# A change to a kernel

A Trainium2 kernel in Tile. Each change is traced through the code before it is run; then its result is given, and at the end why.

## The inputs

From the reference program:

~~~python
kernel_name = 'mk_adaln_attn_ffn_d2_seqx_r4_903e4a'
~~~

The reference program's inputs, by name, type and shape:

~~~text
x: float32 [8, 512, 256]
cond_1024: float32 [8, 256]
L0_cond_weight: float32 [1, 256, 256, 1]
L0_attn_adj_rows: int32 [32768]
L0_attn_adj_cols: int32 [32768]
L0_attn_adj_vals: float32 [32768]
L0_attn_wq: float32 [256, 64]
L0_attn_wk: float32 [256, 64]
L0_attn_wv_w: float32 [256, 256]
L0_attn_wv_b: float32 [256]
L0_attn_qkv_w: float32 [256, 1536]
L0_attn_out_w: float32 [512, 256]
L0_attn_out_b: float32 [256]
L0_attn_conv_w: float32 [8, 1, 33, 1]
L0_cond2_Wx: float32 [256, 1024]
L0_cond2_Wh: float32 [256, 1024]
L0_cond2_b: float32 [1024]
L0_ffn_Wq: float32 [256, 1024]
L0_ffn_bq: float32 [1024]
L0_ffn_Wk: float32 [256, 1024]
L0_ffn_bk: float32 [1024]
L0_ffn_Wv: float32 [256, 1024]
L0_ffn_bv: float32 [1024]
L0_ffn_Wr: float32 [256, 16]
L0_ffn_br: float32 [16]
L0_ffn_Wo: float32 [256, 256]
L0_ffn_bo: float32 [256]
L1_cond_base_up: float32 [256, 256]
L1_cond_base_down: float32 [256, 256]
L1_cond_ln_gamma: float32 [256]
L1_cond_ln_beta: float32 [256]
L1_cond_W1: float32 [256, 256]
L1_cond_bias1: float32 [256]
L1_cond_W2: float32 [256, 8192]
L1_cond_bias2: float32 [8192]
L1_attn_norm_weight: float32 [256]
L1_attn_w_qkv: float32 [3072, 256]
L1_attn_w_out: float32 [256, 1024]
L1_attn_persist_mem: float32 [16, 4, 64]
L1_cond2_Wx: float32 [256, 256]
L1_cond2_Wh: float32 [256, 256]
L1_cond2_b: float32 [256]
L1_ffn_gate_w: float32 [256, 16]
L1_ffn_gate_b: float32 [16]
L1_ffn_shared_wg: float32 [256, 128]
L1_ffn_shared_wu: float32 [256, 128]
L1_ffn_shared_wd: float32 [128, 256]
L1_ffn_experts_wg: float32 [16, 256, 128]
L1_ffn_experts_wu: float32 [16, 256, 128]
L1_ffn_experts_wd: float32 [16, 128, 256]
~~~

## The kernel

This version passes the check below. Parts that the changes do not touch are left out, as marked.

~~~python
from contextlib import ExitStack
import numpy as np
import concourse.bass as bass
import concourse.tile as tile
from concourse import mybir
from concourse.masks import make_causal_mask, make_identity
F32 = mybir.dt.float32
I32 = mybir.dt.int32
U32 = mybir.dt.uint32
AF = mybir.ActivationFunctionType
ALU = mybir.AluOpType
AX = mybir.AxisListType
PSUM = bass.MemoryType.PSUM
DRAM = bass.MemoryType.DRAM
P = 128
B = 8
S = 512
D = 256
# ... lines 19 to 25 stand in the diff
        nc = self.nc
        c = es.enter_context(tc.tile_pool(name="const", bufs=1))
        self.ident = c.tile([P, P], F32, name="ident")
        make_identity(nc, self.ident)
        self.ones = c.tile([P, P], F32, name="ones")
        nc.vector.memset(self.ones, 1.0)
        self.cols = c.tile([P, 10], F32, name="cols")
        nc.sync.dma_start(out=self.cols, in_=inp["cols"])
        self.cond = c.tile([B, D], F32, name="cond")
        nc.sync.dma_start(out=self.cond, in_=inp["cond"])
        self.condT = c.tile([P, 2, B], F32, name="condT")
        condp = c.tile([B, D], F32, name="condp")
        nc.sync.dma_start(out=condp, in_=inp["cond_p"])
        self.h0T = c.tile([P, 2, B], F32, name="h0T")
        self.xT = c.tile([P, 2, B, S], F32, name="xT")
        with tc.tile_pool(name="c_ps", bufs=1, space=PSUM) as ps:
            pt = ps.tile([P, 2, B], F32, name="pt")
            for k in range(2):
                nc.tensor.transpose(pt[:, k, :], self.cond[:, k * P : (k + 1) * P], self.ident[:B, :B])
            nc.vector.tensor_copy(self.condT, pt)
            ph = ps.tile([P, 2, B], F32, name="ph")
            for k in range(2):
                nc.tensor.transpose(ph[:, k, :], condp[:, k * P : (k + 1) * P], self.ident[:B, :B])
            nc.vector.tensor_copy(self.h0T, ph)
    def pool(self, es, name, bufs=1, space=None):
        if space is None:
            return es.enter_context(self.tc.tile_pool(name=name, bufs=bufs))
        return es.enter_context(self.tc.tile_pool(name=name, bufs=bufs, space=space))
def bcast_rows(ap, parts, dims, offset=0):
    return bass.AP(ap.tensor, ap.offset + offset, [[0, parts]] + [list(d) for d in dims])
# ... lines 56 to 59 left out
def nystrom(K, dr, denseT, xgT):
    nc, inp = K.nc, K.inp
    ident, ones = K.ident, K.ones
    mm = nc.tensor.matmul
    H, PR, M = 8, 4, 64
    with ExitStack() as es:
        npool = K.pool(es, "n")
        big = K.pool(es, "n_big", 7)
        sp = K.pool(es, "n_s", 2)
# ... lines 69 to 83 left out
        for hh in range(2):
            r = slice(hh * 64, hh * 64 + 64)
            for pr in range(PR):
                nc.gpsimd.tensor_copy(eyes[r, pr, :], ident[r, r])
# ... lines 88 to 97 left out
        for b in range(B):
            nc.vector.tensor_reduce(
                pooled.rearrange("p c (b m) -> p c b m", b=B)[:, :, b, :],
                denseT[:, :, b, :].rearrange("p c (m l) -> p c m l", l=8),
                AX.X,
                ALU.add,
            )
        qlT = big.tile([P, PR, S], F32, name="qlT", tag="big")
        klT = big.tile([P, PR, S], F32, name="klT", tag="big")
# ... lines 107 to 112 left out
        a2 = big.tile([P, PR, B, M], F32, name="a2", tag="big")
# ... lines 114 to 116 left out
        for pr in range(PR):
# ... lines 118 to 122 left out
            nc.vector.tensor_reduce(st2[:, pr, :], p2, AX.X, ALU.max)
            nc.vector.tensor_tensor(a2[:, pr], p2, st2[:, pr, :].unsqueeze(2).to_broadcast([P, B, M]), ALU.subtract)
            nc.scalar.activation(a2[:, pr], a2[:, pr], AF.Exp)
            nc.vector.tensor_reduce(s2[:, pr], a2[:, pr], AX.X, ALU.add)
            nc.vector.reciprocal(s2[:, pr], s2[:, pr])
            nc.vector.tensor_tensor(a2[:, pr], a2[:, pr], s2[:, pr].unsqueeze(2).to_broadcast([P, B, M]), ALU.mult)
            nc.vector.tensor_reduce(s2[:, pr], a2[:, pr], AX.X, ALU.add)
            pc = pq.tile([2, S], F32, name="pc", tag="pq")
            mm(pc, halves, a2[:, pr].rearrange("p b m -> p (b m)"), start=True, stop=True)
            nc.vector.tensor_reduce(cm[:, pr : pr + 1], pc, AX.X, ALU.max)
        nc.vector.tensor_reduce(mx[:, 0:1], s2.rearrange("p r b -> p (r b)"), AX.X, ALU.max)
        nc.vector.tensor_reduce(mx[0:2, 1:2], cm, AX.X, ALU.max)
        pm = pq.tile([1, 2, P], F32, name="pm", tag="pq")
        for i in range(2):
            nc.tensor.transpose(pm[:, i, :], mx[:, i : i + 1], ident)
        m12 = npool.tile([1, 2], F32, name="m12")
        nc.vector.tensor_reduce(m12, pm, AX.X, ALU.max)
# ... lines 140 to 153 left out
        X = npool.tile([P, PR, M], F32, name="X")
        nc.vector.tensor_copy(X, a2[:, :, 0, :])
        pX = pairs(X, eyes, "pX")
        XT = npool.tile([P, PR, M], F32, name="XT")
        nc.scalar.copy(XT, pX)
        Z = zp.tile([P, PR, M], F32, name="Z", tag="Z")
        ZT = zp.tile([P, PR, M], F32, name="ZT", tag="ZT")
        nc.vector.tensor_scalar(Z, XT, rs, None, ALU.mult)
        nc.vector.tensor_scalar(ZT, X, rs, None, ALU.mult)
        for it in range(6):
            py = pairs(XT, Z, "py")
            pyt = pairs(Z, XT, "pyt")
            T = zp.tile([P, PR, M], F32, name="T", tag="T")
            YT = zp.tile([P, PR, M], F32, name="YT", tag="YT")
            nc.vector.scalar_tensor_tensor(T, py, -1.0, eye[:, 0], ALU.mult, ALU.add)
            nc.scalar.copy(YT, pyt)
            for n in (1, 2):
                px = pairs(YT, T, "px")
                T = zp.tile([P, PR, M], F32, name="T", tag="T")
# ... lines 173 to 175 left out
            Z = zp.tile([P, PR, M], F32, name="Z", tag="Z")
# ... lines 177 to 179 left out
        qT = big.tile([P, PR, S], F32, name="qT", tag="big")
        kT = big.tile([P, PR, S], F32, name="kT", tag="big")
# ... lines 182 to 187 left out
        v = big.tile([P, 4, S], F32, name="v", tag="big")
# ... lines 189 to 194 left out
        for pr in range(PR):
# ... lines 196 to 202 left out
            nc.vector.tensor_reduce(nm, p3, AX.X, ALU.max, negate=True)
            nc.scalar.activation(e3, p3, AF.Exp, bias=nm, accum_out=sm)
            nc.vector.reciprocal(sm, sm)
            pt3 = pt_.tile([P, 4, P], F32, name="pt3", tag="pt")
            for c in range(4):
                nc.tensor.transpose(pt3[:, c, :], e3[:, c * P : (c + 1) * P], ident)
# ... lines 209 to 216 left out
        a1T = big.tile([P, PR, S], F32, name="a1T", tag="big")
        for c in range(4):
            a1 = sp.tile([P, PR, 2, M], F32, name="a1")
            mx1 = sp.tile([P, 2, PR], F32, name="mx1")
            for hh in range(2):
# ... lines 222 to 225 left out
                nc.vector.tensor_reduce(mx1[:, hh, :], p1, AX.X, ALU.max)
                nc.vector.tensor_tensor(a1[:, :, hh, :], p1, mx1[:, hh, :].unsqueeze(2).to_broadcast([P, PR, M]), ALU.subtract)
# ... lines 228 to 230 left out
            nc.vector.tensor_reduce(sm1, a1f, AX.X, ALU.add)
            nc.vector.reciprocal(sm1, sm1)
            nc.gpsimd.tensor_tensor(a1f, a1f, sm1.unsqueeze(2).to_broadcast([P, H, M]), ALU.mult)
            pt1 = pt_.tile([P, PR, P], F32, name="pt1", tag="pt")
            for pr in range(PR):
                nc.tensor.transpose(pt1[:, pr, :], a1[:, pr].rearrange("p h m -> p (h m)"), ident)
# ... lines 237 to 240 left out
        oT = big.tile([P, PR, S], F32, name="oT", tag="big")
        for pr in range(PR):
            po = pp.tile([P, S], F32, name="po", tag="po")
            for hh in range(2):
                r = slice(hh * 64, hh * 64 + 64)
                h = 2 * pr + hh
                for j in range(4):
                    lo, hi = max(0, j * P - 16), min(S, j * P + 144)
                    at = lo - (j * P - 16)
                    mm(po[r, lo:hi], v[:, j, h * 64 : h * 64 + 64], toep[:, h, at : at + hi - lo], start=(j == 0), stop=False, skip_group_check=True)
                mm(po[r, :], W2[r, pr, :], a1T[r, pr, :], start=False, stop=True, skip_group_check=True)
            nc.scalar.copy(oT[:, pr, :], po)
        for dc in range(2):
            pg = ps.tile([P, S], F32, name="pg", tag="mm")
            for pr in range(PR):
                mm(pg, outw[:, pr, dc * P : (dc + 1) * P], oT[:, pr, :], start=(pr == 0), stop=(pr == PR - 1))
            nc.vector.tensor_scalar(xgT[:, dc, :], pg, K.cols[:, dc : dc + 1], None, ALU.add)
def modulated(K, denseT):
    nc, inp = K.nc, K.inp
    ident, xT = K.ident, K.xT
    mm = nc.tensor.matmul
    with ExitStack() as es:
        tp = K.pool(es, "a_wt")
        ep = K.pool(es, "a_e", 8)
        sp = K.pool(es, "a_w", 3)
# ... lines 266 to 269 left out
        for b in range(B):
# ... lines 271 to 274 left out
            et.append(t)
# ... lines 276 to 290 left out
        nc.vector.tensor_copy(sel, ident[0:B, 0:B].unsqueeze(2).to_broadcast([B, B, P]))
        for b in range(B):
# ... lines 293 to 297 left out
            for dc in range(2):
                pd = ps.tile([P, 2, D], F32, name="pd", tag="mm")
                for lh in range(2):
                    at = lh * 256 + dc * P
                    for k in range(2):
                        mm(pd[:, lh, :], et[b][:, k, at : at + P], wn[:, k, :], start=(k == 0), stop=(k == 1))
                (nc.scalar.copy if dc else nc.vector.tensor_copy)(denseT[:, dc, b, :].rearrange("p (o lh) -> p lh o", lh=2), pd)
        for b in range(B):
            for dc in range(2):
                pt = ps.tile([P, 2, 2, P], F32, name="pt", tag="mm")
                for k in range(2):
                    for lh in range(2):
                        at = lh * 256 + dc * P
                        nc.tensor.transpose(pt[:, k, lh, :], et[b][:, k, at : at + P], ident)
                nc.scalar.copy(xT[:, dc, b, :].rearrange("p (k i lh) -> p k lh i", k=2, lh=2), pt)
def edge_sums(K, enc0, ps, pq, dr, alpha):
    nc, inp = K.nc, K.inp
    mm = nc.tensor.matmul
    NE = E // P
    with ExitStack() as es:
        xp = K.pool(es, "x")
        sp = K.pool(es, "x_s", 3)
        rows = xp.tile([P, NE], I32, name="rows")
# ... lines 321 to 363 left out
        for c in range(NE):
            nc.gpsimd.indirect_dma_start(
                out=gath[:, c : c + 1],
                out_offset=None,
                in_=sdr[:, :],
                in_offset=bass.IndirectOffsetOnAxis(ap=idx[:, c : c + 1], axis=0),
# ... lines 370 to 372 left out
        GR = 16
        for g in range(NE // GR):
# ... lines 375 to 382 left out
            for c in range(GR):
                at = g * GR + c
# ... lines 385 to 395 left out
        nc.vector.tensor_reduce(nmA, pr, AX.X, ALU.max, negate=True)
# ... lines 397 to 402 left out
    mm = nc.tensor.matmul
# ... lines 404 to 460 left out
    for _ in range(5):
# ... lines 462 to 477 left out
def lstm(K, hT, rest, weights, extra):
    nc, inp = K.nc, K.inp
    ident, xT = K.ident, K.xT
    mm = nc.tensor.matmul
    STT = nc.vector.scalar_tensor_tensor
    XB = GT
    RB = 8
    with ExitStack() as es:
        wp = K.pool(es, "l_w")
        sp = K.pool(es, "l_s", 3)
        rp = K.pool(es, "l_r", 2)
        xp = K.pool(es, "l_xw", 2)
# ... lines 490 to 499 left out
        X = sp.tile([P, 4, 2, B], F32, name="X", tag="X")
        nc.vector.memset(X[:, 3], 0.0)
        def project(t0):
            xw = xp.tile([P, 1024], F32, name="xw", tag="xw")
            px = psx.tile([P, 1024], F32, name="px", tag="px")
            xc = xp.tile([P, 2, P], F32, name="xc", tag="xc")
# ... lines 506 to 524 left out
        for _ in proj:
# ... lines 526 to 528 left out
        ring = None
        seed(0, xw)
        E = mybir.EngineType
        es.enter_context(K.tc.manual_schedule(engines={E.PE, E.Activation, E.DVE}))
        for t in range(S):
            if t % RB == 0:
                last = ring
                ring = rp.tile([P, RB, 2, B], F32, name="ring", tag="ring")
# ... lines 537 to 546 left out
            G = sp.tile([P, 4, 2, 32], F32, name="G", tag="G")
# ... lines 548 to 554 left out
            X = sp.tile([P, 4, 2, B], F32, name="X", tag="X")
# ... lines 556 to 571 left out
        for _ in extra:
            pass
def routed_heads(K, hT, T):
    nc, inp = K.nc, K.inp
    ident, ones, xT = K.ident, K.ones, K.xT
    mm = nc.tensor.matmul
    NH, NA = 16, 4
    with ExitStack() as es:
# ... lines 580 to 584 left out
        sp = K.pool(es, "f_s", 4)
# ... lines 586 to 601 left out
        nc.vector.tensor_reduce(nm, lg, AX.X, ALU.max, negate=True)
# ... lines 603 to 605 left out
        top = wp.tile([B, 8], F32, name="top")
        topi = wp.tile([B, 8], U32, name="topi")
        nc.vector.max(out=top, in_=lg)
        nc.vector.max_index(out=topi, in_max=top, in_values=lg)
# ... lines 610 to 650 left out
        W, Q, V, SM, ET, OT = {}, {}, {}, {}, {}, {}
        def gather(b):
            w = gp.tile([P, 2, NA, 192], F32, name="w", tag="w")
            bs = gp.tile([P, 4, 3], F32, name="bs", tag="bs")
            for k in range(2):
                for s in range(NA):
                    nc.gpsimd.indirect_dma_start(
                        out=w[:, k, s, :],
                        out_offset=None,
                        in_=inp["moh_w"],
                        in_offset=bass.IndirectOffsetOnAxis(ap=wof[:, b, k, s : s + 1], axis=0),
                    )
            for i in range(4):
                nc.gpsimd.indirect_dma_start(
                    out=bs[:, i, :],
                    out_offset=None,
                    in_=inp["moh_b"],
                    in_offset=bass.IndirectOffsetOnAxis(ap=bof[:, b, i : i + 1], axis=0),
# ... lines 669 to 695 left out
        def values(b):
            w = W[b][0]
            v = V[b] = qp.tile([P, 4, NA, 64], F32, name="v", tag="v")
            for cc in range(2):
                pv = pj.tile([P, 2, NA, 64], F32, name="pv", tag="pj")
                for c in range(2):
                    at = (2 * cc + c) * P
# ... lines 703 to 722 left out
        def transposes(b, c):
            sm = SM.pop((b, c))
            ET[b, c] = []
            for a in range(NA):
                pt = ptr.tile([P, 4, P], F32, name="pt", tag="pt")
# ... lines 728 to 746 left out
                px = pj.tile([P, S], F32, name="px", tag="pj")
# ... lines 748 to 784 left out
        self.down = load_kp(nc, wp, inp["base_down"], "down", D)
# ... lines 786 to 805 left out
def adaptive_hidden(K, hT):
    nc, inp = K.nc, K.inp
    mm = nc.tensor.matmul
    with ExitStack() as es:
# ... lines 810 to 821 left out
        nc.vector.tensor_reduce(st[:, 0:1], K.cond, AX.X, ALU.add)
# ... lines 823 to 831 left out
        pt = ps.tile([P, 2, B], F32, name="pt", tag="ps")
        for k in range(2):
            nc.tensor.transpose(pt[:, k, :], xm[:, k * P : (k + 1) * P], K.ident[:B, :B])
        nc.vector.tensor_copy(cT, pt)
# ... lines 836 to 842 left out
    mm = nc.tensor.matmul
    with ExitStack() as es:
        sp = K.pool(es, "d_s", 2)
# ... lines 846 to 860 left out
class Attention:
    def __init__(self, K, T, es):
        self.K, self.T, nc = K, T, K.nc
# ... lines 864 to 869 left out
        self.rp = K.pool(es, "t_r", 3)
# ... lines 871 to 873 left out
        self.sp = K.pool(es, "t_s", 4)
# ... lines 875 to 879 left out
    def bank(self, shape, name):
        return self.pmm.tile(shape, F32, name=name, tag="mm")
    def adapt(self, b):
        K, T, nc, mm = self.K, self.T, self.K.nc, self.K.nc.tensor.matmul
# ... lines 884 to 887 left out
        for dst, base, lhs, rhs in ((Wd, T.down, 2, 3), (Wu, T.up, 1, 0)):
# ... lines 889 to 899 left out
    def residual(self, b):
        K, nc, mm = self.K, self.K.nc, self.K.nc.tensor.matmul
        y = self.yp.tile([P, 2, S], F32, name="y")
        for m in range(2):
            py = self.bank([P, S], "py")
            for k in range(2):
                mm(py, self.Wu[:, k, m * P : (m + 1) * P], self.mid[:, k, :], start=(k == 0), stop=(k == 1))
            nc.vector.tensor_tensor(y[:, m, :], py, K.xT[:, m, b, :], ALU.add)
        self.y = y
    def norm(self, b):
        K, nc, mm, y = self.K, self.K.nc, self.K.nc.tensor.matmul, self.y
# ... lines 911 to 921 left out
    def rotated(self, b, g, i):
        K, T, nc, mm = self.K, self.T, self.K.nc, self.K.nc.tensor.matmul
# ... lines 924 to 928 left out
        A, R = [], []
        for h in range(2):
# ... lines 931 to 933 left out
            a = self.rp.tile([P, S], F32, name="ra", tag="ra")
            r = self.rp.tile([P, S], F32, name="rr", tag="rr")
            nc.vector.tensor_tensor(a, pp, T.cos, ALU.mult)
            nc.vector.tensor_tensor(r, pp, T.sin, ALU.mult)
            A.append(a)
            R.append(r)
        nc.gpsimd.tensor_tensor(t[:, 0, off : off + S], A[0], R[1], ALU.subtract)
        nc.gpsimd.tensor_tensor(t[:, 1, off : off + S], A[1], R[0], ALU.add)
    def values(self, b, g):
        T, nc, mm = self.T, self.K.nc, self.K.nc.tensor.matmul
        v = self.v[b, g] = self.vp.tile([P, 4, D], F32, name="v", tag="v")
        for cc in range(2):
            pv = self.bank([P, 2, D], "pv")
            for i in range(2):
                at = (2 * cc + i) * P
                for k in range(2):
                    mm(pv[:, i, :], self.hn[b][:, k, at : at + P], T.wqkv[:, k, 2048 + g * D : 2048 + (g + 1) * D], start=(k == 0), stop=(k == 1))
            nc.scalar.copy(v[:, 2 * cc : 2 * cc + 2, :], pv)
    def scores(self, b, g, c):
        T, nc, mm = self.T, self.K.nc, self.K.nc.tensor.matmul
# ... lines 954 to 956 left out
        at = slice(c * P, n)
        lo = 4 if c == 3 else 0
        pe = [self.psc.tile([P, S], F32, name="pe", tag="pe") for _ in range(4)]
        for h in range(2):
            for a in range(4):
                r = slice(32 * a, 32 * a + 32)
                mm(pe[a][:, 0 : w - lo], q[r, h, at], k[r, h, lo:w], start=(h == 0), stop=(h == 1))
        sm = [self.mp.tile([P, 4 + S], F32, name="sm", tag="sm") for _ in range(4)]
        nm = self.sp.tile([P, 4], F32, name="nm", tag="nm")
        su = self.sp.tile([P, 4], F32, name="su", tag="su")
        if lo:
            pp = self.bank([P, 4, 4], "ppm")
            for h in range(2):
                mm(pp.rearrange("p a m -> p (a m)"), q[:, h, at], T.pmkd[:, g, h], start=(h == 0), stop=(h == 1))
            first = self.sp.tile([P, 4], F32, name="first", tag="first")
            for a in range(4):
                nc.vector.tensor_scalar(sm[a][:, 0:4], pp[:, a, :], -1.0 / 8.0, None, ALU.mult)
            nc.vector.tensor_reduce(first, pp, AX.X, ALU.max)
            nc.vector.tensor_scalar(first, first, -1.0 / 8.0, None, ALU.mult)
        for a in range(4):
            nc.vector.tensor_tensor_reduce(
                out=sm[a][:, lo:w], in0=pe[a][:, 0 : w - lo], in1=T.mask[:, S - n + lo : 4 + S], scale=-1.0 / 8.0,
                scalar=first[:, a : a + 1] if lo else 3.0e38, op0=ALU.add, op1=ALU.min, accum_out=nm[:, a : a + 1],
# ... lines 980 to 986 left out
        if g == 0:
            self.pme[b, c] = self.sp.tile([P, 16, 4], F32, name="pme", tag=f"pme{c}", bufs=2)
# ... lines 989 to 991 left out
    def transposes(self, b, g, c):
        K, nc = self.K, self.K.nc
        sm = self.sm.pop((b, g, c))
        eT = self.eT[b, g, c] = []
        for a in range(4):
            pt = self.ptr.tile([P, 4, P], F32, name="pt", tag="pt")
            for j in range(c + 1):
                nc.tensor.transpose(pt[:, j, :], sm[a][:, 4 + j * P : 4 + (j + 1) * P], K.ident)
            t = self.ep.tile([P, 4, P], F32, name="eT", tag="eT")
            (nc.scalar.copy if a == 3 else nc.vector.tensor_copy)(t[:, 0 : c + 1, :], pt[:, 0 : c + 1, :])
            eT.append(t)
    def average(self, b, g, c):
        nc, mm = self.K.nc, self.K.nc.tensor.matmul
        eT, v = self.eT.pop((b, g, c)), self.v[b, g]
# ... lines 1006 to 1014 left out
    def output(self, b, dc):
        K, T, nc, mm = self.K, self.T, self.K.nc, self.K.nc.tensor.matmul
        if dc == 0:
            pt = self.bank([64, 4, P], "ptm")
            for c in range(4):
                nc.tensor.transpose(pt[:, c, :], self.pme.pop((b, c)).rearrange("p h m -> p (h m)"), K.ident)
            self.eM = self.yp.tile([64, S], F32, name="eM")
            nc.vector.tensor_copy(self.eM, pt.rearrange("p c q -> p (c q)"))
        o = slice(dc * P, dc * P + P)
        px = self.bank([P, S], "px")
# ... lines 1025 to 1029 left out
def l1_attention(K, T):
    with ExitStack() as es:
        A = Attention(K, T, es)
        A.adapt(0)
        A.residual(0)
        A.norm(0)
        for i in (1, 0):
            A.rotated(0, 0, i)
        A.values(0, 0)
        units = [(b, g, c) for b in range(B) for g in range(4) for c in range(4)]
        for n in range(len(units) + 2):
            if n < len(units):
                b, g, c = units[n]
                A.scores(b, g, c)
                nb, ng = (b, g + 1) if g < 3 else (b + 1, 0)
                if nb < B:
                    if c == 0:
                        A.rotated(nb, ng, 1)
                    elif c == 1:
                        A.rotated(nb, ng, 0)
                    elif c == 2:
                        A.values(nb, ng)
                if c == 3 and g < 3 and b + 1 < B:
                    (A.adapt, A.residual, A.norm)[g](b + 1)
            if 0 < n <= len(units):
                A.transposes(*units[n - 1])
            if n > 1:
                A.average(*units[n - 2])
                b, g, c = units[n - 2]
                if b and g == 0 and c < 2:
                    A.output(b - 1, c)
        for dc in range(2):
            A.output(B - 1, dc)
# ... lines 1063 to 1069 stand in the diff
        K.nc.gpsimd.tensor_copy(xc[:, k].rearrange("p (b t) -> p b t", b=B), K.xT[:, k, :, n * XB : (n + 1) * XB])
    return xc
def rnn_project(K, M):
    for n in range(1, S // XB):
        xc = chunk_x(K, M, n, "xp")
        yield 0
        px = M.psx.tile([P, D], F32, name="px", tag="px")
        for k in range(2):
            K.nc.tensor.matmul(px, xc[:, k], M.wx[:, k, :], start=(k == 0), stop=(k == 1))
            if k == 1:
                M.later(lambda n=n, px=px: K.nc.vector.tensor_tensor(M.xw[:, n, :], px, M.rbias, ALU.add))
            yield 1
def rnn_seed(K, M, t):
    pick = K.ident.rearrange("p (b t) -> p t b", b=B)
    for j in range(4):
        K.nc.tensor.matmul(
            M.pg[t % 2][32 * j : 32 * j + B], pick[:, t % XB, :], M.xw[:, t // XB, 64 * j : 64 * j + 64], start=True, stop=False
        )
def rnn_step(K, M, t):
    nc, mm = K.nc, K.nc.tensor.matmul
    at = t % XB
    if at == 0:
        M.last, M.ring = M.ring, M.rg.tile([P, XB, 2, 32], F32, name="ring", tag="ring")
    pg = M.pg[t % 2]
    for k in range(2):
        hp = K.h0T[:, k, :] if t == 0 else (M.ring[:, at - 1, k, 0:B] if at else M.last[:, XB - 1, k, 0:B])
        for j in range(4):
            mm(pg[32 * j : 32 * j + B], hp, M.wh[:, k, 64 * j : 64 * j + 64], start=False, stop=(k == 1))
    if t + 1 < S:
# ... lines 1099 to 1118 stand in the diff
        xc = chunk_x(K, M, t0 // XB, "xc")
        hk = [hT[:, k].rearrange("p b t -> p (b t)") for k in range(2)]
        yield 0
        yield 0
        po = M.pd.tile([P, D + NE], F32, name="po", tag="pd")
# ... lines 1124 to 1139 stand in the diff
        mm(pw[:, 0], M.wg[:, 1, :], hk[1], start=False, stop=True)
        for k in range(2):
            mm(pw[:, 1], M.wu[:, k, :], hk[k], start=(k == 0), stop=(k == 1))
# ... lines 1143 to 1150 stand in the diff
        later(lambda: nc.vector.tensor_tensor(a, pw[:, 1], a, ALU.mult))
        yield 0
        yield 0
        pd = M.pd.tile([P, D], F32, name="pd", tag="pd")
        mm(pd, a, M.wd, start=True, stop=False)
        yield 1
# ... lines 1157 to 1163 stand in the diff
                acc.rearrange("p (j k r) -> p j k r", j=4, k=2),
                pd.rearrange("p (j k r) -> p j k r", j=4, k=2),
                hr.rearrange("p (k j r) -> p j k r", j=4, k=2),
                ALU.add,
            )
# ... lines 1169 to 1176 stand in the diff
        for i in range(2):
            nc.vector.tensor_tensor(
                oh[i], M.iota.unsqueeze(1).to_broadcast([P, C, NE]), ti[:, :, i : i + 1].to_broadcast([P, C, NE]), ALU.is_equal
            )
        yield 0
        both = rp("both", [C, NE])
        nc.vector.tensor_tensor(both, oh[0], oh[1], ALU.add)
        run, half = rp("run", [C + 1, NE]), rp("half", [C + 1, NE])
        nc.vector.memset(run[:, 0, :], 0.0)
# ... lines 1186 to 1192 stand in the diff
            if d == 2:
                yield 0
        run = src
        yield 0
        pk = M.psx.tile([P, C + 1, NE], F32, name="pk", tag="px")
        mm(pk[:, 0:C, :].rearrange("p c e -> p (c e)"), M.before, both.rearrange("p c e -> p (c e)"), start=True, stop=False)
        mm(pk[:, 0:C, :].rearrange("p c e -> p (c e)"), K.ones, run[:, 0:C, :].rearrange("p c e -> p (c e)"), start=False, stop=True)
        mm(pk[:, C, :], K.ones, run[:, C, :], start=True, stop=True)
        yield 0
        ni, nt, end, base = rp("ni", [NE], I32), rp("nt", [NE]), rp("end", [NE]), rp("base", [NE])
        nc.vector.tensor_scalar(ni, pk[:, C, :], 127.0, None, ALU.add)
        nc.vector.tensor_scalar(ni, ni, 7, None, ALU.arith_shift_right)
        nc.vector.tensor_copy(nt, ni)
        yield 0
        nc.vector.tensor_tensor_scan(end, K.ones[:, 0:NE], nt, 0.0, ALU.mult, ALU.add)
        nc.vector.tensor_tensor(base, end, nt, ALU.subtract)
        nc.vector.tensor_scalar(base, base, float(P), None, ALU.mult)
        yield 0
        rk = rp("rk", [C, NE])
        nc.vector.tensor_tensor(rk, pk[:, 0:C, :], base.unsqueeze(1).to_broadcast([P, C, NE]), ALU.add)
        self.row, rf = rp("row", [C, 2], I32), rp("rf", [C, 2])
        for i in range(2):
            nc.vector.tensor_tensor(oh[i], oh[i], rk, ALU.mult)
            nc.vector.tensor_reduce(rf[:, :, i], oh[i], AX.X, ALU.add)
# ... lines 1217 to 1236 stand in the diff
        yield 0
        nc.vector.tensor_scalar(ex, ex, float(NE - 1), float(P), ALU.min, ALU.mult)
        self.wrow = rp("wrow", [NT], I32)
        nc.vector.tensor_scalar(self.wrow, ex, M.pcol, None, ALU.add)
        rs = rp("rs", [C])
        self.tw = rp("tw", [C, 2])
        nc.vector.tensor_tensor(rs, top[:, :, 0], top[:, :, 1], ALU.add)
        yield 0
# ... lines 1245 to 1259 stand in the diff
            if k == 0:
                T[m] = M.pxt.tile([P, 2, P], F32, name="pt", tag="xt"), M.sp.tile([P, 2, P], F32, name="xT", tag="xT")
            pt, xT = T[m]
            nc.tensor.transpose(pt[:, k, :], X[m][:, k * P : (k + 1) * P], K.ident)
            later(lambda: nc.scalar.copy(xT[:, k, :], pt[:, k, :]))
# ... lines 1265 to 1290 stand in the diff
                nc.sync.dma_start(out=self.ys[m * P : (m + 1) * P, :], in_=y)
# ... lines 1292 to 1302 stand in the diff
                    if m + 1 < NT:
# ... lines 1304 to 1342 stand in the diff
        zero = wp.tile([P, D], F32, name="zero")
        nc.vector.memset(zero, 0.0)
        for i in range(2):
            nc.scalar.dma_start(
                out=M.xs[i].rearrange("(m p) d -> p m d", p=P), in_=zero.unsqueeze(1).to_broadcast([P, M.NT, D])
            )
        M.experts = inp["experts"]
        M.wx = load_kp(nc, wp, inp["rnn_wx"], "wx", 256)
        M.wh = load_kp(nc, wp, inp["rnn_wh"], "wh", 256)
        M.rbias = wp.tile([P, D], F32, name="rbias")
        nc.sync.dma_start(out=M.rbias, in_=inp["rnn_b"].partition_broadcast(P))
        M.wr = load_kp(nc, wp, inp["gate_w"], "wr", 16)
        M.rb = wp.tile([P, 16], F32, name="rb")
        nc.sync.dma_start(out=M.rb, in_=inp["gate_b"].partition_broadcast(P))
        M.wg = load_kp(nc, wp, inp["shared_wg"], "wg", P)
        M.wu = load_kp(nc, wp, inp["shared_wu"], "wu", P)
        M.wd = wp.tile([P, D], F32, name="wd")
        nc.sync.dma_start(out=M.wd, in_=inp["shared_wd"])
        M.iota = wp.tile([P, 16], F32, name="iota")
        M.tile = wp.tile([P, M.NT], F32, name="tile")
        M.pcol = wp.tile([P, 1], F32, name="pcol")
        col = wp.tile([P, P], F32, name="col")
        for t, n, m in ((M.iota, 16, 0), (M.tile, M.NT, 0), (M.pcol, 1, 1), (col, P, 0)):
            nc.gpsimd.iota(t, [[1, n]], base=0, channel_multiplier=m, allow_small_or_imprecise_dtypes=True)
        M.before = wp.tile([P, P], F32, name="before")
        nc.vector.tensor_scalar(M.before, col, M.pcol, None, ALU.is_gt)
        M.out = out
        M.xw = wp.tile([P, S // XB, D], F32, name="xw")
        M.rp = K.pool(es, "m_r", 2)
        M.sp = K.pool(es, "m_s", 4)
        M.wp = K.pool(es, "m_e", 7)
        M.ap = K.pool(es, "m_a", 2)
        M.rg = K.pool(es, "m_rg", 3)
        M.hp = K.pool(es, "m_h", 2)
        M.psx = K.pool(es, "m_px", 1, PSUM)
        psg = K.pool(es, "m_pg", 1, PSUM)
        M.pg = [psg.tile([P, 64], F32, name=f"pg{i}") for i in range(2)]
        for t in M.pg:
            nc.vector.memset(t, 0.0)
        M.pxt = K.pool(es, "m_xt", 1, PSUM)
        M.pgu = K.pool(es, "m_gu", 2, PSUM)
        M.pd = K.pool(es, "m_pd", 2, PSUM)
        M.ring = None
        xc = chunk_x(K, M, 0, "xp")
        px = M.psx.tile([P, D], F32, name="px", tag="px")
        for k in range(2):
            nc.tensor.matmul(px, xc[:, k], M.wx[:, k, :], start=(k == 0), stop=(k == 1))
        nc.vector.tensor_tensor(M.xw[:, 0, :], px, M.rbias, ALU.add)
        due = []
        M.later = due.append
        rnn_seed(K, M, 0)
        E = mybir.EngineType
        def consume():
            now = due[:]
            due.clear()
            for f in now:
                f()
        def advance(queue):
            while queue:
                used = next(queue[0], None)
                if used is not None:
                    return used
                queue.pop(0)
            return 0
# ... lines 1407 to 1440 stand in the diff
    "lstm_wx", "lstm_wh", "lstm_b", "moh_w", "moh_b", "moh_wr", "moh_br", "moh_wo",
    "ada_w1", "ada_w2", "ada_b2", "ln_gamma", "ln_beta", "base_down", "base_upT",
    "w_qkvT", "w_outT", "cos", "sin", "pm_k", "pm_kd", "pm_v",
    "rnn_wx", "rnn_wh", "rnn_b", "gate_w", "gate_b", "shared_wg", "shared_wu", "shared_wd", "experts",
]
def two_layers_kernel(tc, *args):
    inp, out = dict(zip(NAMES, args)), args[-1]
    with ExitStack() as es:
        K = State(tc, inp, es)
        with tc.tile_pool(name="wd", bufs=1, space=DRAM) as dp, ExitStack() as eh:
            wd = dp.tile([B, 8192], F32, name="wd")
            gT = eh.enter_context(tc.tile_pool(name="gT", bufs=1, side="right")).tile([P, 2, B], F32, name="gT")
            el = eh.enter_context(ExitStack())
            def states():
                hp = eh.enter_context(tc.tile_pool(name="hT", bufs=1, side="right"))
                lw = el.enter_context(tc.tile_pool(name="l_w", bufs=1, side="right"))
# ... lines 1457 to 1462 left out
            with ExitStack() as e1:
                T = Layer1(K, e1, wd)
# ... lines 1465 to 1474 left out
def lay_out(i):
# ... lines 1476 to 1482 left out
    def gates(w):
        w = w.reshape(w.shape[:-1] + (4, 4, 64))
        return w[..., [0, 1, 3, 2], :, :].swapaxes(-2, -3).reshape(w.shape[:-3] + (1024,))
    def rank_major(w):
        w = w.reshape(w.shape[:-1] + (4, D, 8)).swapaxes(-1, -2)
        return np.stack([w[..., n, :, F].transpose(1, 2, 0) if n % 2 == 0 and w.ndim > 3 else w[..., n, :, :][..., F] if n % 2 == 0 else w[..., n, :, :] for n in range(4)], -3).reshape(w.shape[:-3] + (-1,))
# ... lines 1489 to 1503 left out
    return dict(
# ... lines 1505 to 1523 left out
        rows=i["L0_attn_adj_rows"],
# ... lines 1525 to 1553 left out
        experts=np.concatenate(
# ... lines 1555 to 1562 left out
def kernel(**inputs):
    import concourse.bacc as _bacc
    from concourse.bass_utils import run_bass_kernel_spmd as _run
# ... lines 1566 to 1568 left out
    for name in NAMES:
        a = np.ascontiguousarray(laid[name])
        arrays[f"in_{name}_dram"] = a
        args.append(nc.dram_tensor(f"in_{name}_dram", a.shape, mybir.dt.from_np(a.dtype), kind="ExternalInput").ap())
    args.append(nc.dram_tensor("out_0_dram", (B, S, D), F32, kind="ExternalOutput").ap())
# ... lines 1574 to 1577 left out
~~~

## The check

Each version is built for the chip and then run in the instruction-level simulator with its race detector on. The run must end, and the outputs must be finite and agree with the reference within bounds. A version can fail by a data race, a semaphore race, a deadlock, NaN or inf, wrong values, a read of memory that it has not written, or a refusal by the build. The simulator fills memory that was never written with NaN and refuses most reads of bytes that still belong to an earlier tile. Tile gives a tile its slot at its first write; tiles of one tag take their slots in the order in which the code first writes them, while other ready work may be reordered; a deadlock over slots is found when the kernel is built.

## Change 1, to the kernel above

~~~diff
--- before.py
+++ after.py
@@ -19,7 +19,6 @@
 E = 32768
 NEG = -1.0e30
 GT = 16
-TB = 128
 class State:
     def __init__(self, tc, inp, es):
         self.tc, self.nc, self.inp = tc, tc.nc, inp
@@ -1063,7 +1062,7 @@
 class Scope:
     pass
 XB = 16
-NB = S // TB
+BLOCKS = (6, 8, 11, 7)
 def chunk_x(K, M, n, tag):
     xc = M.hp.tile([P, 2, P], F32, name=tag, tag=tag)
     for k in range(2):
@@ -1099,20 +1098,26 @@
         rnn_seed(K, M, t + 1)
     h = M.hp.tile([P, 64], F32, name="h", tag="h")
     nc.scalar.activation(h, pg, AF.Tanh)
-    nc.vector.transpose(M.ring[:, at].rearrange("p k b -> p (k b)"), h)
+    M.pace = nc.vector.transpose(M.ring[:, at].rearrange("p k b -> p (k b)"), h)
 class Experts:
     NE = 16
     def __init__(self, K, M, nb):
         self.K, self.M, self.nb = K, M, nb
+        self.C, self.first = BLOCKS[nb], sum(BLOCKS[:nb])
+        self.NT = (2 * P * self.C + self.NE * (P - 1)) // P
         self.xs, self.ys = M.xs[nb % 2], M.ys[nb % 2]
         self.hr, self.acc = [], []
-        self.top, self.topi = self.rp("top", [8, 8]), self.rp("topi", [8, 8], U32)
+        self.top, self.topi = self.rp("top", [self.C, 8]), self.rp("topi", [self.C, 8], U32)
     def rp(self, name, shape, dt=F32):
-        return self.M.rp.tile([P] + shape, dt, name=name, tag=name)
+        most = {self.C: max(BLOCKS), self.C + 1: max(BLOCKS) + 1, self.NT: 2 * max(BLOCKS) + 15}.get(shape[0], shape[0])
+        return self.M.rp.tile([P, most] + shape[1:], dt, name=name, tag=name)[:, 0 : shape[0]]
+    def paced(self, dma):
+        info = mybir.DependencyInfo(mybir.DependencyClass.Sync, mybir.DependencyReason.SCHED_ONLY)
+        self.K.tc.add_manual_dep(dma.ins, self.M.pace.ins.name, info, reason="one at a time")
     def chunk(self, c, ring):
         K, M, NE = self.K, self.M, self.NE
         nc, mm, later = K.nc, K.nc.tensor.matmul, M.later
-        t0 = self.nb * TB + c * XB
+        t0 = (self.first + c) * XB
         hT = M.hp.tile([P, 2, B, XB], F32, name="hT", tag="hT")
         for k in range(2):
             nc.gpsimd.tensor_copy(hT[:, k], ring[:, :, k, 0:B].rearrange("p t b -> p b t"))
@@ -1124,16 +1129,21 @@
         pr, pt = po[:, D:], po[:, 0:D].rearrange("p (k t) -> p k t", k=2)
         for k in range(2):
             mm(pr, hk[k], M.wr[:, k, :], start=(k == 0), stop=(k == 1))
-        for k in range(2):
-            nc.tensor.transpose(pt[:, k, :], hk[k], K.ident)
-        hr = M.ap.tile([P, D], F32, name="hr", tag="hr", bufs=18)
-        self.hr.append(hr)
         rl = M.sp.tile([P, NE], F32, name="rl", tag="rl")
         def logits():
             nc.vector.tensor_tensor(rl, pr, M.rb, ALU.add)
             nc.scalar.activation(rl, rl, AF.Sigmoid)
+        later(logits)
+        yield 1
+        for k in range(2):
+            nc.tensor.transpose(pt[:, k, :], hk[k], K.ident)
+        hr = M.ap.tile([P, D], F32, name="hr", tag="hr", bufs=16)
+        self.hr.append(hr)
+        def turned():
             nc.scalar.copy(hr, po[:, 0:D])
-        later(logits)
+            nc.vector.max(out=self.top[:, c, :], in_=rl)
+            nc.vector.max_index(out=self.topi[:, c, :], in_max=self.top[:, c, :], in_values=rl)
+        later(turned)
         pw = M.pgu.tile([P, 2, P], F32, name="pw", tag="gu")
         mm(pw[:, 0], M.wg[:, 0, :], hk[0], start=True, stop=False)
         yield 1
@@ -1143,8 +1153,6 @@
         a = M.sp.tile([P, P], F32, name="a", tag="a")
         def act():
             nc.scalar.activation(a, pw[:, 0], AF.Sigmoid)
-            nc.vector.max(out=self.top[:, c, :], in_=rl)
-            nc.vector.max_index(out=self.topi[:, c, :], in_max=self.top[:, c, :], in_values=rl)
             nc.vector.tensor_tensor(a, pw[:, 0], a, ALU.mult)
         later(act)
         yield 1
@@ -1157,7 +1165,7 @@
         pj = pd.rearrange("p (j k r) -> p k j r", j=4, k=2)
         for k in range(2):
             mm(pj[:, k], xc[:, k], K.ident, start=False, stop=(k == 1))
-        acc = M.ap.tile([P, D], F32, name="acc", tag="acc", bufs=22)
+        acc = M.ap.tile([P, D], F32, name="acc", tag="acc", bufs=27)
         self.acc.append(acc)
         later(
             lambda: nc.vector.tensor_tensor(
@@ -1169,8 +1177,8 @@
         )
         yield 1
     def rank(self):
-        K, M, NE, NT, rp, top = self.K, self.M, self.NE, self.M.NT, self.rp, self.top
-        nc, mm, C = K.nc, K.nc.tensor.matmul, TB // XB
+        K, M, NE, NT, C, rp, top = self.K, self.M, self.NE, self.NT, self.C, self.rp, self.top
+        nc, mm = K.nc, K.nc.tensor.matmul
         ti = rp("ti", [C, 2])
         nc.vector.tensor_copy(ti, self.topi[:, :, 0:2])
         oh = [rp(f"oh{i}", [C, NE]) for i in range(2)]
@@ -1186,7 +1194,7 @@
         nc.vector.tensor_copy(run[:, 1 : C + 1, :], both)
         yield 0
         src, dst = run, half
-        for d in (1, 2, 4):
+        for d in (1, 2, 4, 8)[: 3 + (C > 8)]:
             nc.vector.tensor_copy(dst[:, 0:d, :], src[:, 0:d, :])
             nc.vector.tensor_tensor(dst[:, d:, :], src[:, d:, :], src[:, 0 : C + 1 - d, :], ALU.add)
             src, dst = dst, src
@@ -1217,20 +1225,9 @@
             if i == 0:
                 yield 0
         nc.vector.tensor_copy(self.row, rf)
-        group = f"scatter{self.nb}"
-        for c in range(C):
-            for i in range(2):
-                w = nc.gpsimd.indirect_dma_start(
-                    out=self.xs[:, :],
-                    out_offset=bass.IndirectOffsetOnAxis(ap=self.row[:, c, i : i + 1], axis=0),
-                    in_=self.hr[c],
-                    in_offset=None,
-                )
-                K.tc.declare_no_dep(w.ins, group=group, reason="rows of their own")
-                K.tc.add_to_no_dep_group(group, w.ins)
         yield 0
-        le = M.rp.tile([P, NT, NE], F32, name="le", tag="le", bufs=1)
-        nc.vector.tensor_tensor(le, end.unsqueeze(1).to_broadcast([P, NT, NE]), M.tile.unsqueeze(2).to_broadcast([P, NT, NE]), ALU.is_le)
+        le = M.rp.tile([P, 2 * max(BLOCKS) + 15, NE], F32, name="le", tag="le", bufs=1)[:, 0:NT]
+        nc.vector.tensor_tensor(le, end.unsqueeze(1).to_broadcast([P, NT, NE]), M.tile[:, 0:NT].unsqueeze(2).to_broadcast([P, NT, NE]), ALU.is_le)
         yield 0
         ex = rp("ex", [NT])
         nc.vector.tensor_reduce(ex, le, AX.X, ALU.add)
@@ -1245,15 +1242,28 @@
         nc.vector.reciprocal(rs, rs)
         nc.vector.tensor_tensor(self.tw, top[:, :, 0:2], rs.unsqueeze(2).to_broadcast([P, C, 2]), ALU.mult)
         yield 0
+        group = f"scatter{self.nb}"
+        for c in range(C):
+            for i in range(2):
+                w = nc.gpsimd.indirect_dma_start(
+                    out=self.xs[:, :],
+                    out_offset=bass.IndirectOffsetOnAxis(ap=self.row[:, c, i : i + 1], axis=0),
+                    in_=self.hr[c],
+                    in_offset=None,
+                )
+                self.paced(w)
+                K.tc.declare_no_dep(w.ins, group=group, reason="rows of their own")
+                K.tc.add_to_no_dep_group(group, w.ins)
+                yield 0
+                yield 0
     def tiles(self):
-        K, M, NT = self.K, self.M, self.M.NT
+        K, M, NT = self.K, self.M, self.NT
         nc, mm, later = K.nc, K.nc.tensor.matmul, M.later
         W, X, G, A, T = {}, {}, {}, {}, {}
         def fetch(m):
             W[m] = M.wp.tile([P, 768], F32, name="w", tag="w")
-            nc.gpsimd.indirect_dma_start(
-                out=W[m], out_offset=None, in_=M.experts, in_offset=bass.IndirectOffsetOnAxis(ap=self.wrow[:, m : m + 1], axis=0)
-            )
+            row = nc.sync.value_load(self.wrow[0:1, m : m + 1], min_val=0, max_val=(self.NE - 1) * P)
+            nc.sync.dma_start(out=W[m], in_=M.experts[bass.ds(row, P), :])
             X[m] = M.sp.tile([P, D], F32, name="x", tag="x")
             nc.sync.dma_start(out=X[m], in_=self.xs[m * P : (m + 1) * P, :])
         def turn(m, k):
@@ -1265,26 +1275,26 @@
             if k == 1:
                 T.pop(m)
                 X[m] = xT
-        def gate(m, k):
-            if k == 0:
+        def gate(m, g):
+            if g == 0:
                 G[m] = M.pgu.tile([P, 2, P], F32, name="pg", tag="gu")
-            mm(G[m].rearrange("p g i -> p (g i)"), X[m][:, k, :], W[m][:, k * D : (k + 1) * D], start=(k == 0), stop=(k == 1))
-            if k == 1:
+            pg = G[m]
+            for k in range(2):
+                mm(pg[:, g], W[m][:, k * D + g * P : k * D + (g + 1) * P], X[m][:, k, :], start=(k == 0), stop=(k == 1))
+            if g == 0:
+                a = A[m] = M.sp.tile([P, P], F32, name="ea", tag="ea")
+                def silu():
+                    nc.scalar.activation(a, pg[:, 0], AF.Sigmoid)
+                    nc.vector.tensor_tensor(a, pg[:, 0], a, ALU.mult)
+                later(silu)
+            else:
                 X.pop(m)
-                later(lambda: act(m, G.pop(m)))
-        def act(m, pg):
-            a = A[m] = M.sp.tile([P, P], F32, name="ea", tag="ea")
-            nc.scalar.activation(a, pg[:, 0, :], AF.Sigmoid)
-            nc.vector.tensor_tensor(a, pg[:, 0, :], a, ALU.mult)
-            nc.vector.tensor_tensor(a, pg[:, 1, :], a, ALU.mult)
-        def back(m):
-            pa = M.pd.tile([P, P], F32, name="pa", tag="pd")
-            nc.tensor.transpose(pa, A.pop(m), K.ident)
-            aT = A[m] = M.sp.tile([P, P], F32, name="aT", tag="aT")
-            later(lambda: nc.vector.tensor_copy(aT, pa))
+                G.pop(m)
+                a = A[m]
+                later(lambda: nc.vector.tensor_tensor(a, pg[:, 1], a, ALU.mult))
         def down(m):
             py = M.pd.tile([P, D], F32, name="py", tag="pd")
-            mm(py, A.pop(m), W.pop(m)[:, 2 * D : 3 * D], start=True, stop=True)
+            M.last = mm(py, A.pop(m), W.pop(m)[:, 2 * D : 3 * D], start=True, stop=True)
             def keep():
                 y = M.sp.tile([P, D], F32, name="y", tag="y")
                 nc.scalar.copy(y, py)
@@ -1292,11 +1302,10 @@
             later(keep)
         for m in range(3):
             fetch(m)
-        yield 1
         for k in range(2):
             turn(0, k)
         yield 1
-        for m in range(NT + 2):
+        for m in range(NT + 1):
             for n in range(3):
                 if n < 2 and m < NT:
                     gate(m, n)
@@ -1304,39 +1313,38 @@
                         turn(m + 1, n)
                     yield 1
                 if n == 2:
-                    if 0 <= m - 2 < NT:
-                        down(m - 2)
-                    if 0 <= m - 1 < NT:
-                        back(m - 1)
+                    if m:
+                        down(m - 1)
                     if m + 3 < NT:
                         fetch(m + 3)
                     yield 1
     def collect(self):
         K, M, nc = self.K, self.M, self.K.nc
-        C, Y = TB // XB, {}
+        C, Y = self.C, {}
         for c in range(C + 2):
-            if c < C:
-                for i in range(2):
+            for i in range(2):
+                if c < C:
                     y = Y[c, i] = M.sp.tile([P, D], F32, name="yg", tag="yg", bufs=6)
-                    nc.gpsimd.indirect_dma_start(
-                        out=y, out_offset=None, in_=self.ys[:, :], in_offset=bass.IndirectOffsetOnAxis(ap=self.row[:, c, i : i + 1], axis=0)
+                    self.paced(
+                        nc.gpsimd.indirect_dma_start(
+                            out=y, out_offset=None, in_=self.ys[:, :], in_offset=bass.IndirectOffsetOnAxis(ap=self.row[:, c, i : i + 1], axis=0)
+                        )
                     )
-            yield 0
-            yield 0
+                    for _ in range(2 if M.left else 0):
+                        yield 0
+                if c > 1:
+                    acc = self.acc[c - 2]
+                    nc.vector.scalar_tensor_tensor(acc, Y.pop((c - 2, i)), self.tw[:, c - 2, i : i + 1], acc, ALU.mult, ALU.add)
+                yield 0
             if c > 1:
-                acc = self.acc[c - 2]
-                for i in range(2):
-                    nc.vector.scalar_tensor_tensor(acc, Y.pop((c - 2, i)), self.tw[:, c - 2, i : i + 1], acc, ALU.mult, ALU.add)
-                    if i == 0:
-                        yield 0
-                t0 = self.nb * TB + (c - 2) * XB
+                t0 = (self.first + c - 2) * XB
                 nc.sync.dma_start(out=M.out[:, t0 : t0 + XB, :], in_=acc)
 def rnn_moe(K, out):
     nc, inp = K.nc, K.inp
     with ExitStack() as es:
         wp = K.pool(es, "m_w")
         M = Scope()
-        M.NT = (2 * B * TB + 16 * (P - 1)) // P
+        M.NT = 2 * max(BLOCKS) + 15
         dr = K.pool(es, "m_dram", 1, DRAM)
         M.xs = [dr.tile([M.NT * P, D], F32, name=f"xs{i}") for i in range(2)]
         M.ys = [dr.tile([M.NT * P, D], F32, name=f"ys{i}") for i in range(2)]
@@ -1407,34 +1415,39 @@
         big, ranks, chunks, gathers = [rnn_project(K, M)], [], [], []
         def ranked(x):
             yield from x.rank()
-            for _ in range(20):
+            for _ in range(4):
                 yield 0
             big.append(tiled(x))
         def tiled(x):
             yield from x.tiles()
             gathers.append(x.collect())
+        def chunk(x, c, ring):
+            yield from x.chunk(c, ring)
+            if c == x.C - 1:
+                ranks.append(ranked(x))
+        M.left = True
+        nb, at = -1, 0
         with K.tc.manual_schedule(engines={E.PE, E.Activation, E.DVE}):
             for t in range(S):
-                at = t % XB
-                if t % TB == 0:
-                    blk = Experts(K, M, t // TB)
+                if t % XB == 0:
+                    if t == XB * sum(BLOCKS[: nb + 1]):
+                        nb += 1
+                        block, at = Experts(K, M, nb), 0
                 rnn_step(K, M, t)
                 consume()
                 advance(ranks)
                 advance(gathers)
                 advance(chunks) or advance(big)
-                if at == XB - 1:
-                    chunks.append(blk.chunk(t % TB // XB, M.ring))
-                    if t % TB == TB - 1:
-                        def late(x=blk, ring=M.ring):
-                            yield from x.chunk(TB // XB - 1, ring)
-                            ranks.append(ranked(x))
-                        chunks[-1] = late()
+                if t % XB == XB - 1:
+                    chunks.append(chunk(block, at, M.ring))
+                    at += 1
             while chunks or ranks or big or gathers:
                 consume()
+                M.left = bool(chunks or ranks or big)
                 advance(ranks)
                 advance(gathers)
-                advance(chunks) or advance(big)
+                if advance(chunks) or advance(big):
+                    M.pace = M.last
             consume()
 NAMES = [
     "x", "cond", "cond_p", "cols", "weightT", "qkv_w", "out_w", "wq", "wk", "wv_w", "conv", "rows", "cols_i", "vals",
~~~

### Trace

1. The diff in order.
 - `TB` goes, and `BLOCKS = (6, 8, 11, 7)` arrives.
 - `rnn_step` keeps its DVE transpose as `M.pace`.
 - `Experts` gets `C`, `first`, `NT`, padded `rp` tiles and `paced`.
 - `chunk` moves the transposes into `po` one slot later, moves `max`/`max_index`, and sets `hr` bufs 18 to 16 and `acc` bufs 22 to 27.
 - `rank` uses a per-block C, adds prefix step 8, slices `le`, and moves the scatters to its end, paced.
 - `fetch` loads a register and does a plain DMA on SP.
 - `gate` produces the transposed product, `back` goes, and `down` stores `M.last`.
 - `collect` is paced.
 - `M.NT` becomes 37. The driver creates blocks at the new boundaries and waits 4 instead of 20 slots after ranking.

2. Shapes. 6+8+11+7 = 32 = 512/16. Per block NT = (256C + 2032)//128 = 2C+15, so 27, 31, 37 and 29, with maximum 37. In `rp`, `most` maps C, C+1 and NT to 11, 12 and 37; NE = 16 equals none of these, so `ni` and `nt` keep 16. The prefix for C = 11 has 12 entries, and steps 1, 2, 4, 8 cover them. For C = 8, entry 8 sums entries 1 to 8, which three steps cover. This closes.

3. Does the new `gate` compute the same product? lhsT is `W[m][:, k*D+g*P : ...]` (d by i) and rhs is `X[m][:, k, :]` (d by token), so `pg[:, g]` is i by token, which is what `down` needs as lhsT. Group g=1 opens with `start=True` in the bank of the finished group g=0. The Trainium skill's PSUM page says that `first_mm` clears bits and not data, so `pg[:,0]` stays readable. Closed.

4. Is `M.last` clobbered? `down` stores an instruction in the name `rnn_step` uses for a ring. At `at == 0`, `M.last, M.ring = M.ring, ...` resets it just before the same step reads it; other steps read `M.ring`. Closed for the recurrence. In the tail `M.pace = M.last` needs an instruction, and step 8 looks at that.

5. SBUF at this stage, in bytes: const 36032, m_w 43456, m_r about 14528, m_s 22784, m_e 21504, m_a 44032, m_rg 12288, m_h 6656, in all about 201280 against about 208 KiB. What is printed fits.

6. `po` now lives over two slots. A chunk yields 0,0,1,1,1,0,0,1,1 and then ends. `big` advances only when the chunk yields 0 or has ended, so no `py` is allocated between the logits and `turned`. With two `pd` slots and two `gu` slots, `pw` and one `pg` fit. Closed.

7. The blocks are now ranked at new times, so which work now overlaps? `big` starts with `rnn_project`, three advances per n: `chunk_x` (yield 0), first `px` matmul (yield 1), second `px` matmul plus `later` add (yield 1). With 31 values of n that is 93 advances. Steps 0 to 15 give 16; each later window of 16 gives 11 (offsets 0, 1, 5, 6, 9 to 15), so advance 93 comes at t = 16+112−1 = 127.
 Block 0 formerly had eight chunks, so its rank began after t = 128 plus a chunk. Now chunk 5 is appended at t = 95, runs from 96, and ends at offset 9, t = 105; the rank's first slice is t = 106. It overlaps the projection by about 20 steps.

8. Row and tile lifetimes elsewhere. Block 0 tiles begin near t = 147, end near 271, and collect ends near 312, before block 2's `row` write (near 418). Block 1 collects until about 478, before block 3's rank in the tail. `acc` 27 reuses `acc` 0 after t = 448. Block 2's tiles start near 471, so `down` has stored a matmul in `M.last` again between 496 and 511. These close.

9. What do the overlapping generators share? `M.psx = K.pool(es, "m_px", 1, PSUM)` has one slot per tag, and both `px = M.psx.tile(..., tag="px")` and `pk = M.psx.tile([P, C + 1, NE], ..., tag="px")` use tag `px`. Is either live when the other is first written?
 Rank slices: 106 `oh`; 107 `both` and `run`; 108 d = 1, 2; 109 d = 4; 110 the `pk` matmuls; 111 `ni` reads `pk`; 112 scan; 113 `rk` reads `pk`.
 Projection advances: window 6 opens with number 72 at t = 96; 76 falls at 105, 80 at 109, 81 at 110, 82 at 111, 83 at 112. Numbers equal to 2 mod 3 write a new `px`: 80 at t = 109 and 83 at t = 112. Number 81 is the second matmul of the `px` from 80.

10. At t = 110 `advance(ranks)` comes before `advance(big)`. So PE order is: first `px` matmul (t = 109), the step of t = 110, the `pk` matmuls, then the second `px` matmul. `pk` needs the only slot, held by a `px` whose second matmul stands behind `pk` on PE and whose add on DVE is traced at t = 111's `consume`. `manual_schedule(engines={E.PE, E.Activation, E.DVE})` fixes those engines to code order. `pk` waits for the release of `px`, and that release waits for a matmul behind `pk`: a cycle.

11. Does a shift of one step save it? `pk` is held from its matmuls to `rk`, three slices later, and the projection writes a fresh `px` every third advance with `big` running every step from 105 to 113. In this run the next `px` at t = 112 would wait for `rk` at 113, which stands on DVE behind a recurrence transpose that needs PE work behind that `px`. While `big` runs every step, any alignment crosses.

12. Remaining places. `value_load` reads partition 0 of `wrow`, which is 128 times the expert, within its bounds. Paced DMAs depend on instructions already traced. The collect holds at most 5 of 6 `yg` tiles at a time.

13. Forecast: the layout, arithmetic and later lifetimes hold. The earlier first block makes the rank's `pk` contend with the still running projection for one `px` slot under a fixed PE order. That is certain and appears when the kernel is built, as a slot deadlock.

Verdict before the run: it deadlocks (chance of passing: 4 in 100).

### Result

The version deadlocked.

~~~text
DeadlockException: Deadlock detected!
Tile xc_40898 (needed by I-40899, InstTensorCopy from kernel.py::1069) is waiting for a slot of tag 'xc' (without tag= or offset=, a tile's tag is its name) of pool 'm_h' (bufs=2); all of that tag's slots are held by xc_40268, xc_40603.
Tile xp_40389 (needed by I-40390, InstTensorCopy from kernel.py::1069) is waiting for a slot of tag 'xp' (without tag= or offset=, a tile's tag is its name) of pool 'm_h' (bufs=2); all of that tag's slots are held by xp_40178, xp_40243.
Tile pk_40215 (needed by I-40216, InstMatmult from kernel.py::1206) is waiting for a slot of tag 'px' of pool 'm_px' (bufs=1); all of that tag's slots are held by px_40198.
If the tiles on a line above must be live at the same time, raise bufs= for their tag or give some of them another tag.
  line 1587, in kernel: with tile.TileContext(nc) as tc:
~~~

## Trying a fix

Steps 9 and 10 found this fault. `pk_40215` waits for the one `px` slot of `m_px`, held by `px_40198`, whose second matmul stands behind `pk` on PE. `xp_40389` and `xc_40898` are later waiters behind that stall. The repair must order block 0's rank after the projection.

~~~diff
--- before.py
+++ after.py
@@ -1413,6 +1413,9 @@
                 queue.pop(0)
             return 0
-        big, ranks, chunks, gathers = [rnn_project(K, M)], [], [], []
+        projection = rnn_project(K, M)
+        big, ranks, chunks, gathers = [projection], [], [], []
         def ranked(x):
+            while projection in big:
+                yield 0
             yield from x.rank()
             for _ in range(4):
~~~

The last `px` add is traced at t = 128, and `projection` leaves `big` in that step, so the rank starts at 129 and `pk` comes at 133 with no `px` behind it. Block 0's tiles start near 170 and its collect ends near 334, before block 2's `row` near 418. Block 1's collect ends near 489, still before the tail. No PSUM is added. The register loads in `fetch`, not yet run, remain the main risk. Chance of passing: 83 in 100.

The patched version passed the check.

The passing run confirms that removing the overlap clears the slot deadlock and that no second fault shows in the check; the patched version was not run on a chip. The patch cures the fault for the check. It gives up block 0's ranking beside the projection, from t = 106 to 129, and also holds the slices before `pk`, which share no `px` slot. A narrower place for the wait is in `rank`, just before `pk`; it was not run. A second `px` slot has no room, since the PSUM pools printed in `rnn_moe` already take all eight banks.

## Why change 1 failed

Under `manual_schedule`, PE and DVE keep code order, so, while every slot of a tag is held, a new tile of that tag must not be first written ahead of an instruction that the release of those slots needs, if that instruction stands behind the write on the same engine or waits for work that does. The rule comes from slots being given at first write, with that order fixed. Before the change `TB = 128` protected these lines: block 0 had eight chunks, and its rank began only after t = 128, with the projection done.

On a chip. The build stops while the instructions are being ordered, so no program exists and nothing reaches a chip.

The trace in hindsight. The forecast of a slot deadlock was right, and steps 7, 9 and 10 decided it. Step 11's claim that any alignment crosses while `big` runs every step was not tested on other alignments: the patched version removes the overlap. Step 5 adds up what is printed. The failed build did not reach the arithmetic and later lifetimes of steps 2 to 4, 6, 8 and 12; the patched version passed with them, though with block 0's and block 1's work at later times than step 8 gives.

To carry over. When a change moves the start of one generator earlier, recount when the others sharing a tag finish, and check whether a tile can be opened while all slots of the tag are held and an instruction that frees one stands, or waits for work that stands, behind its first write on an engine held to code order.
